# A change to a kernel

A Trainium2 kernel in raw Bass. Each change is traced through the code before it is run; then its result is given, and at the end why.

## The inputs

The reference program's inputs, by name, type and shape:

~~~text
x: float32 [2, 256, 512]
ctx_1024: float32 [2, 512, 128]
mask_SxS2_ff0: float32 [256, 512]
L0_attn_q_weight: float32 [512, 512]
L0_attn_q_scale: float32 [512]
L0_attn_k_weight: float32 [128, 512]
L0_attn_k_scale: float32 [128]
L0_attn_v_weight: float32 [128, 512]
L0_attn_v_scale: float32 [128]
L0_attn_o_weight: float32 [512, 512]
L0_attn_o_scale: float32 [512]
L0_ffn_qweight: int32 [8, 512, 16]
L0_ffn_lut4: float32 [512, 16]
L0_ffn_lut8: float32 [512, 256]
L0_ffn_bias: float32 [512]
~~~

## The kernel

This version passes the check below. Parts that the changes do not touch are left out, as marked.

~~~python
# ... lines 1 to 3 stand in the diff
F32 = mybir.dt.float32
BF16 = mybir.dt.bfloat16
I32 = mybir.dt.int32
U8 = mybir.dt.uint8
ALU = mybir.AluOpType
ACT = mybir.ActivationFunctionType
AX = mybir.AxisListType
P = 128
B, S, D = 2, 256, 512
T2 = 512
H, G, HD = 32, 8, 16
R = H // G
N = B * S
NT = N // P
DT = D // P
QT = S // P
KV = G * HD
VW = 32
Q_PART = (0, 0, 1, 1, 0, 2)
K_PART = (0, 1, 0, 1, 2, 0)
SLOTS = len(Q_PART)
KR = SLOTS * HD
MX_PARTS = 3
KRM = KR + MX_PARTS
MX_ROWS = MX_PARTS * R
HT = P // HD
EPS = 1e-5
LOWEST = -3.4e38
HUGE = 1e6
SAFE = 1e30
LUT = 16
# ... lines 35 to 38 left out
WORDS = D // BITS
UNITS = 2 * B * G
SM_RING = 3
# ... lines 42 to 61 stand in the diff
def batch(u):
    return u // G % B
def group(u):
    return u % G
def key_tiles(u):
    return (T2 if layer(u) else S) // P
def first_chunk(u):
    return sum(key_tiles(v) for v in range(u))
def fills(u):
    return R * QT if layer(u) else R
# ... lines 72 to 74 left out
    return sum(fills(v) for v in range(u))
def head_rows(g):
    return slice(g * R % HT, g * R % HT + R)
def upcoming(u):
    if u + SCORES_AHEAD < L1:
        return [(u + SCORES_AHEAD, i) for i in range(fills(u + SCORES_AHEAD))]
# ... lines 81 to 86 stand in the diff
        held = []
        for n in range(LUT // 2):
            place, after = (-1, 0) if n == 0 else free_at.pop(0)
            fills_.append((o, n, place, after))
            steps.append(("leaf", o, n, place))
            held.append((0, place))
            while len(held) > 1 and held[-1][0] == held[-2][0]:
                level, source = held.pop()
                into = held.pop()[1]
                merges += 1
                steps.append(("merge", o, level + 1, into, source))
                free_at.append((source, merges))
# ... lines 99 to 120 stand in the diff
    def side_at(c, what, t):
        SIDE[c].append((what, t))
    for b in range(B):
        for n, t in enumerate(range(b * QT, (b + 1) * QT)):
# ... lines 125 to 131 stand in the diff
            side_at(at + (5 + 2 * n) * late, "turn_x2", t)
            side_at(at + (16 + 2 * n) * late, "ffn", t)
    SIDE[first_chunk(UNITS)].sort(key=lambda s: ("norm_x2", "turn_x2", "ffn").index(s[0]))
    for o in range(DT):
# ... lines 136 to 142 stand in the diff
        def sb(name, shape, dt=F32):
            return stack.enter_context(nc.sbuf_tensor(name, shape, dt))
        def sem(name):
            return stack.enter_context(nc.semaphore(name))
        ident = sb("ident", [P, P])
        ones = sb("ones", [P, P])
# ... lines 149 to 151 left out
        woT = sb("woT", [P, DT, D])
        x = sb("x", [P, NT, D])
        O = sb("O", [P, NT, D])
        QA = sb("QA", [P, B, HT, DT, S], BF16)
        KA1 = sb("KA1", [P, G, N], BF16)
        KA2 = sb("KA2", [P, G, B * T2], BF16)
        V1 = sb("V1", [P, NT, G, VW])
        V2 = sb("V2", [P, B * T2 // P, G, VW])
        SM = sb("SM", [P, SM_RING, R * QT, T2])
        PTs = sb("PTs", [P, PT_RING, R * S])
        maskq = sb("maskq", [P, QT, T2])
        mx = sb("mx", [P, MX_RING, R * QT])
        mx_left = sb("mx_left", [P, R * QT])
        rsum = sb("rsum", [P, QT, R, 1])
        masks = sb("masks", [P, DT, PLANES, WORDS, 8], I32)
# ... lines 167 to 179 stand in the diff
        limit = sb("limit", [P, 4])
        guard_tmp = sb("guard_tmp", [P, 2, P])
# ... lines 182 to 191 left out
        wo_raw = free(1, 0, DT * D).rearrange("p (i o) -> p i o", i=DT)
# ... lines 193 to 195 left out
        kf = free(2, 2 * T2, N)
        abs_o = SM[:, 2, DT + 1:DT + 1 + D // S, 0:S]
# ... lines 198 to 204 stand in the diff
                   for flat in (O[:].rearrange("p t d -> p (t d)").bitcast(BF16), x[:].rearrange("p t d -> p (t d)").bitcast(BF16))]
        k_parts = V2[:].rearrange("p a g v -> p (a g v)").bitcast(BF16)[:, 0:3 * N].rearrange("p (s n) -> p s n", s=3)
        c_parts = free(0, 0, DT * D).bitcast(BF16)[:, 0:3 * B * T2].rearrange("p (s n) -> p s n", s=3)
        bit = masks[:].rearrange("p o c w b -> p o c (w b)").bitcast(U8).rearrange("p o c (w b k) -> p o c w k b", w=WORDS, k=4)
        OT = wkvT[:, 0, :]
        x2T = wkvT[:, 1:3, :].rearrange("p a (b n) -> p (a b) n", n=P)
# ... lines 211 to 229 stand in the diff
        ld_planes = sem("ld_planes")
        ld_x = sem("ld_x")
# ... lines 232 to 234 left out
        ld_wo = sem("ld_wo")
# ... lines 236 to 238 left out
        ld_lut = sem("ld_lut")
        const_ready = sem("const_ready")
        pool_own = sem("pool_own")
# ... lines 242 to 251 stand in the diff
        q_ready = sem("q_ready")
        q_out = sem("q_out")
        v_out = sem("v_out")
        q_split = sem("q_split")
        c_split = sem("c_split")
        v2_ready = sem("v2_ready")
# ... lines 258 to 264 stand in the diff
        a_full = sem("a_full")
        sm_ready = sem("sm_ready")
# ... lines 267 to 272 left out
        pm_free = sem("pm_free")
        ps_full = sem("ps_full")
        ps_free = sem("ps_free")
# ... lines 276 to 282 stand in the diff
        y_sent = sem("y_sent")
        block = stack.enter_context(nc.Block())
        def dma_tile(eng, dst, src, s):
            eng.dma_start(dst, src).then_inc(s, 16)
        @block.sync
        def _(sp):
# ... lines 289 to 299 left out
            def send_q(n):
                b, o0, o1 = Q_SENDS[n]
                sp.wait_ge(q_split, 2 + n)
                for s in range(SLOTS):
                    dma_tile(sp, QA[s * HD:(s + 1) * HD, b, :, o0:o1, :], q_parts[b][:, Q_PART[s], o0:o1, :], qa_ready[n])
            sp.wait_ge(q_split, 1)
# ... lines 306 to 308 left out
            sp.wait_ge(qa_ready[-1], 16 * SLOTS)
            dma_tile(sp, x[:], x_tok.rearrange("(t p) d -> p t d", p=P), ld_xn)
            sp.wait_ge(c_split, 1)
            send_k(KA2, c_parts, ka2_ready)
            sp.wait_ge(scales, 4)
            dma_tile(sp, maskq[:], mask.rearrange("(t p) k -> p t k", p=P), ld_mask)
            def rows_of_x1(b, o0, o1, ready):
# ... lines 316 to 322 stand in the diff
                rows_of_x1(b, EARLY * R * HD // P, DT, qa2_rest[b])
            for t in range(NT):
                sp.wait_ge(y_ready, t + 1)
                dma_tile(sp, out[t * P:(t + 1) * P, :], O[:, t, :], y_sent)
            sp.wait_ge(y_sent, 16 * NT)
        @block.gpsimd
        def _(pool):
            own = [0]
            def link(ins):
                own[0] += 1
                ins.then_inc(pool_own, 1)
                pool.wait_ge(pool_own, own[0])
            nc.gpsimd.memset(ones[:], 1.0)
            link(nc.gpsimd.memset(ident[:], 0.0))
            nc.gpsimd.affine_select(out=ident[:], in_=ident[:], compare_op=ALU.not_equal, fill=1.0, base=0,
                                    pattern=[[-1, P]], channel_multiplier=1).then_inc(const_ready, 1)
            link(nc.gpsimd.memset(V1[:], 0.0))
            nc.gpsimd.memset(V1[:, :, :, HD:HD + 1], 1.0).then_inc(const_ready, 1)
            pool.wait_ge(const_ready, 2)
            nc.gpsimd.memset(KA1[KR:KRM], -1.0).then_inc(const_ready, 1)
# ... lines 343 to 348 stand in the diff
                    pool.wait_ge(rows_full, u - 1)
                split_ = [mxb[:, u % 2, :, s * R:(s + 1) * R].rearrange("p q r -> p r q") for s in range(MX_PARTS)]
                whole = mx[:, u % MX_RING, :].rearrange("p (r q) -> p r q", q=QT)
                left = mx_left[:].rearrange("p (r q) -> p r q", q=QT)
                link(nc.gpsimd.tensor_copy(split_[0], whole))
# ... lines 354 to 364 stand in the diff
                link(nc.gpsimd.tensor_copy(c_parts[:, 0], cT))
                yield
# ... lines 367 to 370 left out
                nc.gpsimd.tensor_tensor(c_parts[:, 2], cT, c_parts[:, 1], ALU.subtract).then_inc(c_split, 1)
                yield
                pool.wait_ge(ka1_ready, 16 * SLOTS)
# ... lines 374 to 376 left out
                nc.gpsimd.tensor_copy(V2[:, :, :, 0:HD], cN.rearrange("p (t g d) -> p t g d", g=G, d=HD)).then_inc(v2_ready, 1)
                yield
                pool.wait_ge(signs, 3)
                pool.wait_ge(scales, 4)
# ... lines 381 to 397 stand in the diff
            def keep_x1(t):
                pool.wait_ge(x1_ready, t + 1)
                nc.gpsimd.tensor_copy(x[:, t].rearrange("p (o h d) -> p o h d", o=DT, d=HD), by_dim(O[:, t])).then_inc(x1_kept, 1)
# ... lines 401 to 407 left out
        def _(act):
            own = [0]
            def link(ins):
                own[0] += 1
                ins.then_inc(act_own, 1)
                act.wait_ge(act_own, own[0])
# ... lines 414 to 418 left out
            nc.scalar.activation(wkvT[:], wkv_raw, ACT.Sign).then_inc(signs, 1)
            act.wait_ge(ld_wq, 16)
            nc.scalar.activation(wqT[:], wq_raw, ACT.Sign).then_inc(signs, 1)
            act.wait_ge(scales, 1)
            act.wait_ge(q_ready, 1)
# ... lines 424 to 435 stand in the diff
                    act.wait_ge(pv_done, c - PT_RING + 1)
                for j in range(2):
                    act.wait_ge(t_full, 2 * c + j + 1)
                    nc.scalar.activation(PTs[:, c % PT_RING, j * 512:(j + 1) * 512], PT[:, (2 * c + j) % T_RING, :],
# ... lines 440 to 473 stand in the diff
                rows(u)
            for u in range(UNITS):
                for k in range(key_tiles(u)):
                    exps(u, k)
                    if k == 0 and u + ROWS_AHEAD < L1:
                        rows(u + ROWS_AHEAD)
                    if k == 0 and u >= 1:
# ... lines 481 to 487 stand in the diff
                side(what, t)
        @block.vector
        def _(dve):
            own = [0]
            def link(ins):
                own[0] += 1
                ins.then_inc(dve_own, 1)
                dve.wait_ge(dve_own, own[0])
            def step(ins):
                own[0] += 1
                ins.then_inc(dve_own, 1)
                value = own[0]
                yield
                dve.wait_ge(dve_own, value)
# ... lines 502 to 528 left out
                def step(ins):
                    guards[0] += 1
                    ins.then_inc(guarded, 1)
                    dve.wait_ge(guarded, guards[0])
# ... lines 533 to 583 left out
            def output_scales():
                dve.wait_ge(sums_ready, 3)
# ... lines 586 to 592 left out
            def weights():
                for n in range(Q_FIRST, len(Q_SENDS)):
                    yield from split_q(n)
                dve.wait_ge(ld_planes, 16)
# ... lines 597 to 611 stand in the diff
                        dve.wait_ge(merged, merges[0])
            merges = [0]
            def maxima(u, i):
                f = first_fill(u) + i
                dve.wait_ge(a_full, f + 1)
                if u >= MX_RING and i == 0:
                    dve.wait_ge(mx_split, min(u - MX_RING + 1, L1))
                if layer(u):
                    if u >= L1 + SM_RING:
# ... lines 621 to 637 stand in the diff
            def normalise(u):
                if u == 0:
                    for n in range(Q_FIRST):
                        dve.wait_ge(qa_ready[n], 16 * SLOTS)
                if u >= L1 and group(u) == 0:
                    dve.wait_ge(x1_kept, QT * (batch(u) + 1))
                dve.wait_ge(pm_full, u + 1)
                pm = PM[:, 0:QT * P].rearrange("p (q r v) -> p q r v", q=QT, r=R)
                ready = step(vec.reciprocal(rsum[:], pm[:, :, :, HD:HD + 1]))
                next(ready)
# ... lines 648 to 658 stand in the diff
                    ins = vec.bn_stats(stats[:, i], src[i])
                    if i == n - 1:
                        yield from step(ins)
                for i in range(n):
                    ins = vec.bn_aggr(mv[:, i], stats[:, i])
                yield from step(ins)
# ... lines 665 to 675 stand in the diff
                yield
                dve.wait_ge(ready, t + n)
            def side(what, t):
                if what == "project_o":
                    if t == 0:
                        dve.wait_ge(ld_xn, 16)
                    dve.wait_ge(ps_full, PS_USE[(what, t)] + 1)
                    guard(o_fits, HUGE, *columns(PS[:].rearrange("p (a n) -> p a n", a=1)))
                    vec.tensor_tensor(tmp[:], PS[:], x[:, t], ALU.add).then_inc(ps_free, 1)
# ... lines 685 to 708 stand in the diff
                        yield from layernorm(sums_, [x[:, t + i] for i in range(QT)], x2_ready, t)
                if what == "ffn":
                    dve.wait_ge(x2_ready, t + 1)
                    yield from step(vec.tensor_tensor(tmp[:], x[:, t], biasb[:], ALU.add))
                    dve.wait_ge(ps_full, PS_USE[(what, t)] + 1)
                    vec.tensor_tensor(tmp[:], tmp[:], ps_bank(what, t), ALU.add).then_inc(ps_free, 1)
                    yield
                    dve.wait_ge(ps_free, PS_USE[(what, t)] + 1)
# ... lines 717 to 728 left out
            for u in range(SCORES_AHEAD):
                for i in range(fills(u)):
# ... lines 731 to 741 stand in the diff
                        maxima(v, i)
                    now[0] = first_chunk(u) + k
# ... lines 744 to 757 left out
        def _(pe):
            mm = nc.tensor.matmul
            def sums(cols, total, n, ready):
                pe.wait_ge(abs_ready, ready)
                if n == 1:
                    last = mm(cols, total, ones[:, 0:1], start=True, stop=True)
                else:
                    last = mm(cols, ones[:], total, start=True, stop=True)
                return last
            pe.wait_ge(const_ready, 1)
# ... lines 768 to 770 left out
            pe.wait_ge(signs, 1)
            for i in range(DT):
                last = mm(PA[:, 0, :], wkvT[:, i, 0:KV], xT[:, i, :], start=(i == 0), stop=(i == DT - 1))
            last.then_inc(q_ready, 1)
            sums(PM[:, DT:DT + 1], abs_kv[:, 0:KV], 1, 1)
# ... lines 776 to 781 stand in the diff
                    last.then_inc(q_ready, 1)
            pe.wait_ge(signs, 2)
            project_q(0, range(1))
            pe.wait_ge(scales, 1)
            for o in range(DT):
                last = sums(PM[:, o:o + 1], abs_q[:, o * P:(o + 1) * P], 1, 2)
            mm(PM[:, B_COL:B_COL + 4], ones[:], bound[:, 0:4], start=True, stop=True).then_inc(sums_ready, 1)
# ... lines 789 to 793 left out
            last.then_inc(q_ready, 1)
            project_q(1, range(DT))
            def scores(u, i):
                f = first_fill(u) + i
                b, g = batch(u), group(u)
                if i == 0:
                    if layer(u):
                        pe.wait_ge(ka2_ready, 16 * SLOTS)
                    else:
                        pe.wait_ge(ka1_ready, 16 * SLOTS)
                        sends = [n for n, (sb_, o0, o1) in enumerate(Q_SENDS) if sb_ == b and o0 <= g * R * HD // P < o1]
                        pe.wait_ge(qa_ready[sends[0]], 16 * SLOTS)
                if layer(u) and g == 0 and i == 0:
# ... lines 807 to 822 stand in the diff
                pe.wait_ge(mx_split, u + 1)
                if u == 0:
# ... lines 825 to 833 stand in the diff
                n = 2 * c + j
                if n < T_RING:
                    pe.wait_ge(q_out, 1 + B * DT)
                else:
# ... lines 838 to 844 stand in the diff
                c = first_chunk(u) + k
                n = 2 * c + j
                pe.wait_ge(exp_done, n - T_RING + 1)
                for i in range(4 * j, 4 * j + 4):
                    if k == 0:
                        pe.wait_ge(sub_done, R * QT * (u - L1) + i // QT + (i % QT) * R + 1)
                    last = nc.tensor.transpose(PT[:, n % T_RING, (i % 4) * P:(i % 4 + 1) * P],
                                               SM[:, u % SM_RING, i, k * P:(k + 1) * P], ident[:])
                last.then_inc(t_full, 1)
            def product(u, k):
                c = first_chunk(u) + k
                pe.wait_ge(exp_done, 2 * c + 2)
# ... lines 857 to 863 stand in the diff
                for r in range(R):
                    last = mm(PO[VW * r:VW * (r + 1), 0:S], V[:, batch(u) * key_tiles(u) + k, group(u), :],
                              PTs[:, c % PT_RING, r * S:(r + 1) * S], start=(k == 0), stop=(k == key_tiles(u) - 1),
                              tile_position=(0, VW * r))
                last.then_inc(pv_done, 1)
# ... lines 869 to 878 left out
            def turn_unit(u):
# ... lines 880 to 882 left out
                else:
                    pe.wait_ge(pm_free, u)
                for q in range(QT):
                    last = nc.tensor.transpose(PM[:, q * P:(q + 1) * P], OT[:, q * P:(q + 1) * P], ident[:])
                last.then_inc(pm_full, 1)
            def side(what, t):
# ... lines 889 to 892 left out
                if what == "turn_o":
                    pe.wait_ge(pm_free, (t // QT + 1) * G)
                if what == "turn_x1":
                    pe.wait_ge(x1_ready, t + 1)
                if what == "turn_x2":
# ... lines 898 to 903 stand in the diff
                    pe.wait_ge(wo_scaled, DT)
                    pe.wait_ge(ps_free, PS_USE[("turn_o", t)] + 1)
                    for i in range(DT):
                        last = mm(PS[:], tile[:, i, :], woT[:, i, :], start=(i == 0), stop=(i == DT - 1))
                elif what == "ffn":
                    turned = ("turn_x2", t if t < NT - QT else NT - 1)
# ... lines 910 to 917 stand in the diff
            for i in range(fills(0)):
                scores(0, i)
# ... lines 920 to 928 stand in the diff
                    due = ahead[k * len(ahead) // key_tiles(u):(k + 1) * len(ahead) // key_tiles(u)]
                    for j in range(2):
                        if layer(u):
                            turn(u, k, j)
                        else:
# ... lines 934 to 952 stand in the diff
            warm(PT[:, 0], WARM[1])
            for what, t in SIDE[first_chunk(UNITS)]:
                side(what, t)
_OUT = ((B, S, D), "float32")
def kernel(**inputs):
# ... lines 958 to 977 left out
    for name, v in lay.items():
        v = np.ascontiguousarray(v)
        arrays[f"in_{name}"] = v
        args.append(nc.dram_tensor(f"in_{name}", v.shape, mybir.dt.from_np(v.dtype), kind="ExternalInput").ap())
# ... lines 982 to 985 left out
~~~

## The check

Each version is built for the chip and then run in the instruction-level simulator with its race detector on. The run must end, and the outputs must be finite and agree with the reference within bounds. A version can fail by a data race, a semaphore race, a deadlock, NaN or inf, wrong values, a read of memory that it has not written, or a refusal by the build. The simulator fills memory that was never written with NaN and refuses most reads of bytes that still belong to an earlier tile. The race detector takes semaphore waits and drains, with what follows from them, as order. Queue order serves between TensorE's matmuls and transposes, except in the row-tile case below; on another engine it does not order a compute instruction's write after an earlier compute instruction's read, whatever the distance. It also counts as data races, when nothing orders them, two engines on one PSUM bank and 32-partition quadrant, reads included; two matmuls from different row tiles of one tiling mode into one bank and quadrant; and two Pool instructions in which different Q7 cores both read or both write the same 16 partitions, the cores being counted from each operand's start partition. A wait on an engine's compute instruction covers its earlier compute instructions. Most reads of SBUF or PSUM bytes last written under another tensor's name are refused, padding included.

## Change 1, to the kernel above

~~~diff
--- before.py
+++ after.py
@@ -1,3 +1,4 @@
+import math
 from contextlib import ExitStack
 import concourse.bass as bass
 from concourse import mybir
@@ -42,20 +43,23 @@
 MX_RING = 4
 L1 = B * G
 X1_KEPT = {L1 + 9: 2, L1 + 10: 3}
-ROWS_AHEAD = 2
-SCORES_AHEAD = 3
+ROWS_AHEAD = 1
+SCORES_AHEAD = 2
 PT_RING = 3
-T_RING = 3
-Q_SENDS = ((0, 0, 1), (0, 1, 2), (0, 2, 4), (1, 0, 4))
+T_RING = 2
+A_RING = 3
+Q_SENDS = ((0, 0, 1), (0, 1, 2), (0, 2, 4), (1, 0, 2), (1, 2, 4))
 Q_FIRST = 3
-SPREAD = (((0, 2), (4, 6)), ((0, 3), (7, 10)))
+SPREAD = (((0, 2), (4, 7)), ((0, 3), (7, 10)))
 STEPS = (4, 3)
 MORE_STEPS = ((G + 1, (0, 0, 6, 0, 6, 0, 0, 0, 4, 0)),
               (2 * G + 1, (0, 0, 0, 9, 0, 0, 0, 0)),
               (3 * G + 1, (0, 0, 0, 0, 0, 0, 0, 0)))
-LAG = {"norm_x2": 0, "project_o": 1, "ffn": 1, "turn_x1": 1, "turn_o": 0, "turn_x2": 0, "turn_w": 0}
-Q_STEPS = 5
-AHEAD = 3
+LAG = {"norm_x2": 0, "project_o": 1, "ffn": 1, "turn_x1": 0, "second_x1": 0, "third_x1": 0, "turn_o": 0, "turn_x2": 0, "turn_w": 0}
+X1_PARTS = ("turn_x1", "second_x1", "third_x1")
+Q_STEPS = 13
+FIRST_LEAF = 7
+CLAMP = 2.0 ** 125
 WARM = (28, 28)
 def layer(u):
     return u // (B * G)
@@ -81,6 +85,13 @@
     if L1 <= u + 2 < UNITS:
         return [(u + 2, i) for i in range(fills(u + 2))]
     return []
+def root_scales():
+    scales_ = [1.0]
+    for _ in range(3):
+        scales_.append(-math.copysign((abs(scales_[-1]) / 2) ** (1 / 3), scales_[-1]))
+    return scales_[:0:-1]
+ROOT_SCALES = root_scales()
+ROOT_GUESS = 0x5EF9DFC0 - (1 << 31)
 def table_plan():
     steps, fills_, free_at, merges = [], [], [(i, 0) for i in range(LEAVES)], 0
     for o in range(DT):
@@ -99,22 +110,35 @@
                 held.append((level + 1, into))
     return steps, fills_
 def table_pace():
-    steps, _ = table_plan()
-    pace, left = {}, Q_STEPS + len(steps)
+    steps, leaves = table_plan()
+    merges = [n for n, step in enumerate(steps) if step[0] == "merge"]
+    slots = [(u, k) for u in range(FIRST_LEAF, L1) for k in range(1 + (u >= G + 3))] + [(u, k) for u in range(L1, UNITS) for k in (0, 2)]
+    slots = slots[:len(leaves)]
+    fill_pace = {first_chunk(u) + k: 1 for u, k in slots}
+    clamp_pace = {}
+    for u, k in slots:
+        at = (u + 2, R * QT - 1 if k else R * QT - 3)
+        clamp_pace[at] = clamp_pace.get(at, 0) + 1
+    pace, done, began = {}, -Q_STEPS, {}
     for u in range(UNITS):
         for k in range(key_tiles(u)):
+            c = first_chunk(u) + k
             busy = u in (G + 1, G + 2, G + 3) and k == 0 or layer(u) and k == 3
-            pace[first_chunk(u) + k] = n = min(left, 0 if busy else 1)
-            left -= n
-    assert left == 0
-    fill_pace, done, n = {}, -Q_STEPS, 0
-    kinds = [s[0] for s in steps]
-    for c in sorted(pace):
-        done += pace[c]
-        due = sum(k == "leaf" for k in kinds[:max(done + AHEAD, 0)])
-        fill_pace[c] = due - n
-        n = due
-    return pace, fill_pace
+            pace[c] = 0
+            if busy or done == len(merges):
+                continue
+            if done >= 0:
+                whole = sum(step[0] == "leaf" for step in steps[:merges[done]])
+                at, half = slots[whole - 1]
+                if (u, k) < (at + 1, 0) if not half else (u, k) < (at + 1, 1):
+                    continue
+                began[done + 1] = c
+            pace[c] = 1
+            done += 1
+    assert done == len(merges)
+    for (u, k), (_, _, _, freed) in zip(slots, leaves):
+        assert not freed or began[freed] < first_chunk(u) + k
+    return pace, fill_pace, clamp_pace
 def kernel_body(nc, x_tok, x_T, wq_T, wkv_T, wo_T, scales_in, v_scale, o_scale,
                 ctx, ctx_T, mask, qweight, lut4, bias, out):
     SIDE = {c: [] for c in range(first_chunk(UNITS) + 1)}
@@ -125,7 +149,8 @@
             at = first_chunk(G * (b + 1) + 1)
             side_at(at + SPREAD[b][0][n], "turn_o", t)
             side_at(at + SPREAD[b][0][n] + 1, "project_o", t)
-            side_at(at + SPREAD[b][1][n], "turn_x1", t)
+            for part, what in enumerate(X1_PARTS):
+                side_at(at + SPREAD[b][1][n] + part, what, t)
             at = first_chunk(B * G + G * (b + 1) + 1) if b < B - 1 else first_chunk(UNITS)
             late = b < B - 1
             side_at(at, "norm_x2", t)
@@ -136,7 +161,7 @@
         side_at(first_chunk(3 * G + 4) + o, "turn_w", o)
     EXTRA = {first_chunk(first) + n: count for first, counts in MORE_STEPS for n, count in enumerate(counts)}
     STEPS_LOW, FILLS_LOW = table_plan()
-    PACE, FILL_PACE = table_pace()
+    PACE, FILL_PACE, CLAMP_PACE = table_pace()
     order = [s for c in sorted(SIDE) for s in SIDE[c] if s[0] != "norm_x2"]
     PS_USE = {what: n for n, what in enumerate(order)}
     with ExitStack() as stack:
@@ -167,13 +192,18 @@
         leaf = sb("leaf", [P, LEAVES - DT, D])
         lut = sb("lut", [P, DT, LUT])
         vo_scales = maskq[:].rearrange("p q t -> p (q t)")[:, 0:KV + D]
+        clamp_high = sb("clamp_high", [P, DT, LUT // 2])
+        clamp_low = sb("clamp_low", [P, DT, LUT // 2])
+        clamp_scale = sb("clamp_scale", [P, DT, LUT // 2])
+        clamp_bias = sb("clamp_bias", [P, DT, LUT // 2])
         planes = sb("planes", [P, DT, PLANES, WORDS], I32)
         scl = sb("scl", [P, DT + 1])
         wsum = sb("wsum", [P, DT + 1])
         biasb = sb("biasb", [P, D])
         oT = sb("oT", [P, DT, P])
-        xq = sb("xq", [P, 2, DT, P])
+        tmp2 = sb("tmp2", [P, D])
         parts = sb("parts", [P, 3, DT, S], BF16)
+        minus = sb("minus", [P, P], BF16)
         tmp = sb("tmp", [P, D])
         bound = sb("bound", [P, 4])
         fits = sb("fits", [P, 2], I32)
@@ -198,7 +228,6 @@
         sv = free(2, 3 * T2, KV)
         identb = free(2, 3 * T2 + KV, P // 2).bitcast(BF16)
         mxb = free(2, 3 * T2 + KV + P // 2, QT * P).bitcast(BF16).rearrange("p (a q n) -> p a q n", a=2, q=QT)
-        mx_rows = SM[0:MX_ROWS, 2, DT, 0:S].bitcast(BF16).rearrange("p (a n) -> p a n", a=2)
         so = tmp[:]
         B_COL = 8
         q_parts = [flat[:, 0:3 * DT * S].rearrange("p (s o n) -> p s o n", s=3, o=DT)
@@ -211,19 +240,22 @@
         w_low = xT
         def place(n, o):
             return w_low[:, o] if n < 0 else wqT[:, n] if n < DT else leaf[:, n - DT]
+        def x1_part(what, t):
+            return parts[:, X1_PARTS.index(what), :, t % QT * P:(t % QT + 1) * P]
         def by_dim(row):
             return row.rearrange("p (o d h) -> p o h d", o=DT, d=HD)
         def inputs(row):
             return row.rearrange("p (w k b) -> p w k b", w=WORDS, k=4)
         w_lowT = wqT
         PT = stack.enter_context(nc.psum_tensor("PT", [P, T_RING, 512], F32))
-        PA = stack.enter_context(nc.psum_tensor("PA", [P, 2, 512], F32))
+        PA = stack.enter_context(nc.psum_tensor("PA", [P, A_RING, 512], F32))
         PO = stack.enter_context(nc.psum_tensor("PO", [P, 512], F32))
+        maxima_rows = [PO[VW * j:VW * j + MX_PARTS, S:2 * S].bitcast(BF16).rearrange("p (r n) -> p r n", r=2) for j in range(2)]
         PM = stack.enter_context(nc.psum_tensor("PM", [P, 512], F32))
         PS = stack.enter_context(nc.psum_tensor("PS", [P, 512], F32))
         def q_psum(b, o):
-            bank = 2 * b + o // 2
-            return (PS[:] if bank == 3 else PT[:, bank, :])[:, (o % 2) * S:(o % 2 + 1) * S]
+            bank = PS[:] if (b, o // 2) == (1, 0) else PT[:, 0 if b else o // 2, :]
+            return bank[:, (o % 2) * S:(o % 2 + 1) * S]
         LAST_BANKS = {("turn_x2", NT - 1): PA[:, 0], ("ffn", NT - 2): PA[:, 1], ("ffn", NT - 1): PT[:, 0]}
         def ps_bank(what, t):
             return LAST_BANKS.get((what, t), PS[:])
@@ -242,10 +274,14 @@
         dve_own = sem("dve_own")
         guarded = sem("guarded")
         act_own = sem("act_own")
-        leaf_filled = sem("leaf_filled")
+        masks_ready = sem("masks_ready")
+        clamps = sem("clamps")
+        leaf_signed = sem("leaf_signed")
+        leaf_ready = sem("leaf_ready")
         merged = sem("merged")
         signs = sem("signs")
         abs_ready = sem("abs_ready")
+        wo_sums = sem("wo_sums")
         sums_ready = sem("sums_ready")
         scales = sem("scales")
         wo_scaled = sem("wo_scaled")
@@ -258,7 +294,6 @@
         mx_split = sem("mx_split")
         rows_full = sem("rows_full")
         rows_out = sem("rows_out")
-        rows_in = [sem(f"rows_in{i}") for i in range(2)]
         qa_ready = [sem(f"qa_ready{n}") for n in range(len(Q_SENDS))]
         ka1_ready = sem("ka1_ready")
         ka2_ready = sem("ka2_ready")
@@ -276,7 +311,6 @@
         x1_ready = sem("x1_ready")
         x1_kept = sem("x1_kept")
         x2_ready = sem("x2_ready")
-        x1_split = sem("x1_split")
         qa2_first = [sem(f"qa2_first{b}") for b in range(B)]
         qa2_rest = [sem(f"qa2_rest{b}") for b in range(B)]
         y_ready = sem("y_ready")
@@ -316,7 +350,7 @@
                 for s in range(SLOTS):
                     dma_tile(sp, QA[s * HD:(s + 1) * HD, b, :, o0:o1, :], parts[:, Q_PART[s], o0:o1, :], ready)
             for b in range(B):
-                sp.wait_ge(x1_split, QT * (b + 1))
+                sp.wait_ge(ps_free, PS_USE[(X1_PARTS[-1], QT * (b + 1) - 1)] + 1)
                 sp.wait_ge(a_full, first_fill(G * (b + 1)))
                 sp.wait_ge(t_full, 2 * first_chunk(G * (b + 1)))
                 rows_of_x1(b, 0, EARLY * R * HD // P, qa2_first[b])
@@ -343,6 +377,7 @@
             pool.wait_ge(const_ready, 3)
             link(nc.gpsimd.memset(mxb, 0.0))
             nc.gpsimd.tensor_copy(identb, ident[:]).then_inc(const_ready, 1)
+            nc.gpsimd.tensor_scalar(minus[:], ident[:], -(HD ** 0.5), None, ALU.mult).then_inc(const_ready, 1)
             def split_maxima(u):
                 pool.wait_ge(sm_ready, first_fill(u + 1))
                 if u >= 2:
@@ -354,11 +389,13 @@
                 link(nc.gpsimd.tensor_tensor(left, whole, split_[0], ALU.subtract))
                 link(nc.gpsimd.tensor_copy(split_[1], left))
                 nc.gpsimd.tensor_tensor(split_[2], left, split_[1], ALU.subtract).then_inc(mx_split, 1)
-            def send_maxima(u):
-                pool.wait_ge(rows_out, u + 1)
-                b, g = batch(u), group(u)
-                dma_tile(pool, QA[KR:KRM, b, head_rows(g), g * R // HT, :], mx_rows[:, u % 2, :], rows_in[u % 2])
             def split_context():
+                pool.wait_ge(signs, 4)
+                link(nc.gpsimd.tensor_tensor(wo_raw[:, 0:2], wo_raw[:, 0:2], wo_raw[:, 2:4], ALU.add))
+                yield
+                nc.gpsimd.tensor_tensor(abs_o, wo_raw[:, 0].rearrange("p (a o) -> p a o", o=S),
+                                        wo_raw[:, 1].rearrange("p (a o) -> p a o", o=S), ALU.add).then_inc(wo_sums, 1)
+                yield
                 pool.wait_ge(ld_ctx, 32)
                 pool.wait_ge(abs_ready, 2)
                 pool.wait_ge(signs, 2)
@@ -381,17 +418,29 @@
                 for i in range(DT):
                     nc.gpsimd.tensor_tensor(woT[:, i, :], woT[:, i, :], so, ALU.mult).then_inc(wo_scaled, 1)
                     yield
+            def clamp(o, n, where):
+                clamped[0] += 1
+                pool.wait_ge(leaf_signed, clamped[0])
+                row = place(where, o)
+                nc.gpsimd.tensor_scalar(row, row, clamp_high[:, o, n:n + 1], clamp_low[:, o, n:n + 1],
+                                        ALU.min, ALU.max).then_inc(leaf_ready, 1)
+            clamped = [0]
+            leaves_left = iter(FILLS_LOW)
             def shift(u):
                 for i in range(R * QT):
                     pool.wait_ge(sm_ready, first_fill(u) + i + 1)
                     n = row_block(u, i)
                     row = SM[:, u % SM_RING, n, :]
                     nc.gpsimd.tensor_scalar(row, row, -1.0, mx[:, u % MX_RING, n:n + 1], ALU.mult, ALU.add).then_inc(sub_done, 1)
+                    for _ in range(CLAMP_PACE.get((u, i), 0)):
+                        clamp(*next(leaves_left)[:3])
             between = split_context()
             for u in range(L1):
                 split_maxima(u)
-                send_maxima(u)
-                if u >= 1:
+                for i in range(R * QT):
+                    for _ in range(CLAMP_PACE.get((u, i), 0)):
+                        clamp(*next(leaves_left)[:3])
+                for _ in range(2 * (1 <= u <= 4 or 7 <= u <= 8)):
                     next(between, None)
             for _ in between:
                 pass
@@ -424,12 +473,14 @@
             nc.scalar.activation(kf, PA[:, 0, :], ACT.Copy, scale=wsum[:, 4:5]).then_inc(q_out, 1)
             act.wait_ge(scales, 2)
             for b in range(B):
+                if b == 1:
+                    act.wait_ge(ld_wo, 16)
+                    link(nc.scalar.activation(woT[:], wo_raw, ACT.Sign))
+                    nc.scalar.activation(wo_raw, wo_raw, ACT.Abs).then_inc(signs, 2)
                 for o in range(DT):
                     act.wait_ge(q_ready, 2 + b * (DT + 1) + (o | 1))
                     nc.scalar.activation(qf[b][:, o], q_psum(b, o), ACT.Copy,
                                          scale=wsum[:, o:o + 1]).then_inc(q_out, 1)
-            act.wait_ge(ld_wo, 16)
-            nc.scalar.activation(woT[:], wo_raw, ACT.Sign).then_inc(signs, 1)
             def exps(u, k):
                 c = first_chunk(u) + k
                 if c >= PT_RING:
@@ -440,34 +491,39 @@
                                          ACT.Exp, scale=-1.0 if layer(u) else 1.0).then_inc(exp_done, 1)
             def rows(u):
                 act.wait_ge(rows_full, u + 1)
-                if u >= 2:
-                    act.wait_ge(rows_in[u % 2], 16 * (u // 2))
-                nc.scalar.activation(mx_rows[:, u % 2, :], PO[0:MX_ROWS, S:2 * S], ACT.Copy).then_inc(rows_out, 1)
+                b, g = batch(u), group(u)
+                heads = head_rows(g)
+                for j in range(2):
+                    nc.scalar.activation(QA[KR:KRM, b, heads.start + 2 * j:heads.start + 2 * j + 2, g * R // HT, :], maxima_rows[j],
+                                         ACT.Copy).then_inc(rows_out, 1)
             def unload(u):
                 act.wait_ge(pv_done, first_chunk(u + 1))
                 if u >= 1:
                     act.wait_ge(pm_full, u)
                 nc.scalar.activation(OT, PO[:, 0:S], ACT.Copy).then_inc(po_free, 1)
             def side(what, t):
-                if what not in ("turn_o", "turn_x1", "turn_x2", "turn_w"):
+                if what not in ("turn_o", "turn_x2", "turn_w") + X1_PARTS:
                     return
                 act.wait_ge(ps_full, PS_USE[(what, t)] + 1)
                 turned = ps_bank(what, t).rearrange("p (o n) -> p o n", o=DT)
                 if what in ("turn_o", "turn_x2"):
                     nc.scalar.activation(oT2[t % 2], turned, ACT.Copy).then_inc(ps_free, 1)
-                if what == "turn_x1":
-                    if t >= 2:
-                        act.wait_ge(x1_split, t - 1)
-                    nc.scalar.activation(xq[:, t % 2], turned, ACT.Copy, scale=HD ** -0.5).then_inc(ps_free, 1)
+                if what in X1_PARTS:
+                    if what == "turn_x1" and t >= QT:
+                        act.wait_ge(qa2_first[t // QT - 1], 16 * SLOTS)
+                        act.wait_ge(qa2_rest[t // QT - 1], 16 * SLOTS)
+                    nc.scalar.activation(x1_part(what, t), turned, ACT.Copy, scale=HD ** -0.5).then_inc(ps_free, 1)
                 if what == "turn_w":
                     nc.scalar.activation(w_lowT[:, :, t * P:(t + 1) * P], turned, ACT.Copy).then_inc(ps_free, 1)
             def fill(o, n, where, merges_before):
                 if where < 0 and o == 0:
-                    act.wait_ge(ld_lut, 32)
+                    act.wait_ge(clamps, 1)
+                    act.wait_ge(masks_ready, 1)
                     act.wait_ge(q_ready, 2 + B * DT)
                 if merges_before:
                     act.wait_ge(merged, merges_before)
-                nc.scalar.activation(place(where, o), lut[:, o, 2 * n:2 * n + 1].broadcast_to([P, D]), ACT.Copy).then_inc(leaf_filled, 1)
+                nc.scalar.activation(inputs(place(where, o)), bit[:, o, 0], ACT.Identity, scale=clamp_scale[:, o, n:n + 1],
+                                     bias=clamp_bias[:, o, n:n + 1]).then_inc(leaf_signed, 1)
             oT2 = (oT[:], x2T)
             fills_left = iter(FILLS_LOW)
             for u in range(ROWS_AHEAD):
@@ -481,7 +537,7 @@
                         unload(u - 1)
                     for what, t in SIDE[first_chunk(u) + k]:
                         side(what, t)
-                    for _ in range(FILL_PACE[first_chunk(u) + k]):
+                    for _ in range(FILL_PACE.get(first_chunk(u) + k, 0)):
                         fill(*next(fills_left))
             unload(UNITS - 1)
             for what, t in SIDE[first_chunk(UNITS)]:
@@ -597,15 +653,27 @@
                 for b in range(8):
                     ins = vec.tensor_scalar(masks[:, :, :, :, b], planes[:], b, 0x01010101,
                                             ALU.logical_shift_right, ALU.bitwise_and)
-                yield from step(ins)
+                    if b == 7:
+                        ins.then_inc(masks_ready, 1)
+                    if b % 2:
+                        yield
+                dve.wait_ge(masks_ready, 1)
+                dve.wait_ge(ld_lut, 32)
+                pairs = lut[:].rearrange("p o (n k) -> p o n k", k=2)
+                even, odd = pairs[:, :, :, 0], pairs[:, :, :, 1]
+                vec.tensor_tensor(clamp_high[:], even, odd, ALU.max)
+                vec.tensor_tensor(clamp_low[:], even, odd, ALU.min)
+                link(vec.tensor_tensor(clamp_bias[:], odd, even, ALU.is_ge))
+                link(vec.tensor_scalar(clamp_bias[:], clamp_bias[:], -2.0 * CLAMP, CLAMP, ALU.mult, ALU.add))
+                vec.tensor_scalar(clamp_scale[:], clamp_bias[:], -2.0, None, ALU.mult).then_inc(clamps, 1)
+                yield
+                dve.wait_ge(clamps, 1)
                 leaves = 0
                 for kind, o, n, into, *source in STEPS_LOW:
                     if kind == "leaf":
                         leaves += 1
-                        dve.wait_ge(leaf_filled, leaves)
-                        ins = vec.copy_predicated(inputs(place(into, o)), bit[:, o, 0], inputs(lut[:, o, 2 * n + 1:2 * n + 2].broadcast_to([P, D])))
-                        yield from step(ins)
                     else:
+                        dve.wait_ge(leaf_ready, leaves)
                         vec.copy_predicated(inputs(place(into, o)), bit[:, o, n], inputs(place(source[0], o))).then_inc(merged, 1)
                         merges[0] += 1
                         yield
@@ -621,17 +689,17 @@
                         dve.wait_ge(t_full, 2 * first_chunk(u - SM_RING + 1))
                     if u == L1 and i == 0:
                         dve.wait_ge(ld_mask, 16)
-                        dve.wait_ge(signs, 3)
+                        dve.wait_ge(wo_sums, 1)
                         dve.wait_ge(ka2_ready, 16 * SLOTS)
                         dve.wait_ge(v2_ready, 1)
-                        dve.wait_ge(rows_in[0], 16 * L1 // 2)
-                        dve.wait_ge(rows_in[1], 16 * L1 // 2)
+                    if u == L1 + 1 and i == 0:
+                        dve.wait_ge(rows_full, L1)
                     n = row_block(u, i)
-                    vec.tensor_tensor_reduce(SM[:, u % SM_RING, n, :], PA[:, f % 2, :], maskq[:, n % QT, :], 1.0, LOWEST,
+                    vec.tensor_tensor_reduce(SM[:, u % SM_RING, n, :], PA[:, f % A_RING, :], maskq[:, n % QT, :], 1.0, LOWEST,
                                              ALU.add, ALU.max, mx[:, u % MX_RING, n:n + 1]).then_inc(sm_ready, 1)
                     tick()
                 else:
-                    vec.tensor_reduce(mx[:, u % MX_RING, QT * i:QT * (i + 1)], PA[:, f % 2, :].rearrange("p (q k) -> p q k", q=QT),
+                    vec.tensor_reduce(mx[:, u % MX_RING, QT * i:QT * (i + 1)], PA[:, f % A_RING, :].rearrange("p (q k) -> p q k", q=QT),
                                       AX.X, ALU.max).then_inc(sm_ready, 1)
                     tick()
                     tick()
@@ -648,11 +716,9 @@
                 tick()
                 next(ready, None)
                 t = batch(u) * QT
-                for q in range(QT):
-                    ins = vec.tensor_tensor(
-                        O[:, t + q, group(u) * R * HD:(group(u) + 1) * R * HD].rearrange("p (r d) -> p r d", r=R),
-                        pm[:, q, :, 0:HD], rsum[:, q].broadcast_to([P, R, HD]), ALU.mult)
-                ins.then_inc(pm_free, 1)
+                vec.tensor_tensor(
+                    O[:, t:t + QT, group(u) * R * HD:(group(u) + 1) * R * HD].rearrange("p q (r d) -> p q r d", r=R),
+                    pm[:, :, :, 0:HD], rsum[:].broadcast_to([P, QT, R, HD]), ALU.mult).then_inc(pm_free, 1)
             def layernorm(src, dst, ready, t):
                 n = len(src)
                 for i in range(n):
@@ -665,11 +731,14 @@
                 v, y, guess, t1 = var[:, 0:n], root[:, 0, 0:n], root[:, 1, 0:n], root[:, 2, 0:n]
                 yield from step(vec.tensor_scalar(v, mv[:, 0:n, 1], EPS, None, ALU.add))
                 yield from step(vec.tensor_scalar(guess.bitcast(I32), v.bitcast(I32), 1, None, ALU.logical_shift_right))
-                yield from step(vec.tensor_scalar(y.bitcast(I32), guess.bitcast(I32), -1.0, float(0x5F3759DF), ALU.mult, ALU.add))
-                for _ in range(3):
-                    yield from step(vec.scalar_tensor_tensor(out=t1, in0=y, scalar=-0.5, in1=y, op0=ALU.mult, op1=ALU.mult))
-                    yield from step(vec.tensor_tensor(t1, t1, v, ALU.mult))
-                    yield from step(vec.scalar_tensor_tensor(out=y, in0=t1, scalar=1.5, in1=y, op0=ALU.add, op1=ALU.mult))
+                yield from step(vec.tensor_scalar(y.bitcast(I32), guess.bitcast(I32), -1.0, float(ROOT_GUESS), ALU.mult, ALU.add))
+                for scaled in ROOT_SCALES:
+                    if n == 1:
+                        yield from step(vec.scalar_tensor_tensor(out=t1, in0=y, scalar=v, in1=y, op0=ALU.mult, op1=ALU.mult))
+                    else:
+                        yield from step(vec.tensor_tensor(t1, y, v, ALU.mult))
+                        yield from step(vec.tensor_tensor(t1, t1, y, ALU.mult))
+                    yield from step(vec.scalar_tensor_tensor(out=y, in0=t1, scalar=-3.0 * scaled ** 2, in1=y, op0=ALU.add, op1=ALU.mult))
                 for i in range(n):
                     given = src[i] if len(dst[i].shape) == 2 else src[i].rearrange("p (o h d) -> p o h d", o=DT, d=HD)
                     vec.tensor_scalar(dst[i], given, mv[:, i, 0:1], y[:, i:i + 1], ALU.subtract, ALU.mult).then_inc(ready, 1)
@@ -685,24 +754,13 @@
                     yield
                     dve.wait_ge(ps_free, PS_USE[(what, t)] + 1)
                     yield from layernorm([tmp[:]], [by_dim(O[:, t])], x1_ready, t)
-                if what == "turn_x1":
-                    dve.wait_ge(ps_free, PS_USE[(what, t)] + 1)
-                    if t >= QT:
-                        dve.wait_ge(qa2_first[t // QT - 1], 16 * SLOTS)
-                        dve.wait_ge(qa2_rest[t // QT - 1], 16 * SLOTS)
-                    src = xq[:, t % 2]
-                    piece = [parts[:, s, :, t % QT * P:(t % QT + 1) * P] for s in range(3)]
-                    yield from step(vec.tensor_copy(piece[0], src))
-                    yield from step(vec.tensor_tensor(src, src, piece[0], ALU.subtract))
-                    yield from step(vec.tensor_copy(piece[1], src))
-                    yield vec.tensor_tensor(piece[2], src, piece[1], ALU.subtract).then_inc(x1_split, 1)
                 if what == "norm_x2":
                     dve.wait_ge(pm_free, B * G + (t // QT + 1) * G)
                     if t < NT - QT:
                         yield from step(vec.tensor_tensor(tmp[:], O[:, t], x[:, t], ALU.add))
                         yield from layernorm([tmp[:]], [x[:, t]], x2_ready, t)
                     elif t == NT - QT:
-                        sums_ = [tmp[:], xq[:, 0].rearrange("p o n -> p (o n)")]
+                        sums_ = [tmp[:], tmp2[:]]
                         for i in range(QT):
                             ins = vec.tensor_tensor(sums_[i], O[:, t + i], x[:, t + i], ALU.add)
                         yield from step(ins)
@@ -731,11 +789,7 @@
                     maxima(u, i)
             for u in range(UNITS):
                 ahead = upcoming(u)
-                if u == 1:
-                    dve.wait_ge(ld_wo, 16)
-                    vec.tensor_reduce(abs_o, wo_raw.rearrange("p i (a o) -> p a o i", o=S), AX.X, ALU.add,
-                                      apply_absolute_value=True).then_inc(abs_ready, 1)
-                if u == 3:
+                if u == 4:
                     output_scales()
                 for k in range(key_tiles(u)):
                     for v, i in ahead[k * len(ahead) // key_tiles(u):(k + 1) * len(ahead) // key_tiles(u)]:
@@ -776,6 +830,8 @@
             sums(PM[:, P:P + KV], abs_kv[:, KV:2 * KV], KV, 1).then_inc(sums_ready, 1)
             def project_q(b, tiles):
                 for o in tiles:
+                    if (b, o) == (1, 2):
+                        pe.wait_ge(q_out, 1 + 2)
                     for i in range(DT):
                         last = mm(q_psum(b, o), wqT[:, i, o * P:(o + 1) * P], xT[:, i, b * S:(b + 1) * S],
                                   start=(i == 0), stop=(i == DT - 1))
@@ -807,16 +863,16 @@
                     pe.wait_ge(qa2_first[b], 16 * SLOTS)
                 if layer(u) and g == EARLY and i == 0:
                     pe.wait_ge(qa2_rest[b], 16 * SLOTS)
-                if f >= 2:
-                    pe.wait_ge(sm_ready, f - 1)
+                if f >= A_RING:
+                    pe.wait_ge(sm_ready, f - A_RING + 1)
                 elif f == 0:
                     pe.wait_ge(q_out, 1)
                 if layer(u):
                     h, q = g * R + row_block(u, i) // QT, row_block(u, i) % QT
-                    last = mm(PA[:, f % 2, :], QA[0:KR, b, h % HT, h // HT, q * P:(q + 1) * P], KA2[0:KR, g, b * T2:(b + 1) * T2], start=True, stop=True)
+                    last = mm(PA[:, f % A_RING, :], QA[0:KR, b, h % HT, h // HT, q * P:(q + 1) * P], KA2[0:KR, g, b * T2:(b + 1) * T2], start=True, stop=True)
                 else:
                     for q in range(QT):
-                        last = mm(PA[:, f % 2, q * S:(q + 1) * S], QA[0:KR, b, (g * R + i) % HT, g * R // HT, q * P:(q + 1) * P],
+                        last = mm(PA[:, f % A_RING, q * S:(q + 1) * S], QA[0:KR, b, (g * R + i) % HT, g * R // HT, q * P:(q + 1) * P],
                                   KA1[0:KR, g, b * S:(b + 1) * S], start=True, stop=True)
                 last.then_inc(a_full, 1)
             def turn_maxima(u):
@@ -825,9 +881,12 @@
                     pe.wait_ge(v_out, NT)
                     pe.wait_ge(const_ready, 4)
                 else:
-                    pe.wait_ge(rows_out, u)
-                for q in range(QT):
-                    last = mm(PO[:, S + q * P:S + (q + 1) * P], mxb[:, u % 2, q, :], identb, start=True, stop=True)
+                    pe.wait_ge(rows_out, 2 * u)
+                for r in range(R):
+                    for q in range(QT):
+                        last = nc.tensor.transpose(maxima_rows[r // 2][:, r % 2, q * P:(q + 1) * P],
+                                                   mxb[:, u % 2, q, r:r + (MX_PARTS - 1) * R + 1:R], identb,
+                                                   tile_position=(0, VW * (r // 2)))
                 last.then_inc(rows_full, 1)
             def direct(u, k, j):
                 c = first_chunk(u) + k
@@ -838,7 +897,7 @@
                     pe.wait_ge(exp_done, n - T_RING + 1)
                 b, g = batch(u), group(u)
                 if k == 0 and j == 0:
-                    pe.wait_ge(rows_in[u % 2], 16 * (u // 2 + 1))
+                    pe.wait_ge(rows_out, 2 * (u + 1))
                 mm(PT[:, n % T_RING, :], KA1[0:KRM, g, b * S + k * P:b * S + (k + 1) * P],
                    QA[0:KRM, b, g * R % HT + 2 * j:g * R % HT + 2 * j + 2, g * R // HT, :], start=True, stop=True).then_inc(t_full, 1)
             def turn(u, k, j):
@@ -857,7 +916,7 @@
                 if k == 0 and u >= 1:
                     pe.wait_ge(po_free, u)
                 if k == 0 and u < L1:
-                    pe.wait_ge(rows_out, min(u + ROWS_AHEAD + 1, L1))
+                    pe.wait_ge(rows_out, 2 * min(u + ROWS_AHEAD + 1, L1))
                 V = V2 if layer(u) else V1
                 if u == B * G and k == 0:
                     pe.wait_ge(v2_ready, 1)
@@ -898,6 +957,8 @@
                     pe.wait_ge(x2_ready, t + 1)
                 if what == "turn_w":
                     pe.wait_ge(merged, (LUT // 2 - 1) * DT)
+                if what in X1_PARTS[1:]:
+                    pe.wait_ge(const_ready, 5)
                 ps_claim(what, t, n)
                 bank = ps_bank(what, t)
                 if what == "project_o":
@@ -910,8 +971,15 @@
                     pe.wait_ge(ps_free, max(PS_USE[turned], PS_USE[("turn_w", DT - 1)]) + 1)
                     for i in range(DT):
                         last = mm(bank, tile[:, i, :], w_lowT[:, i, :], start=(i == 0), stop=(i == DT - 1))
+                elif what in X1_PARTS[1:]:
+                    last = mm(bank.rearrange("p (o n) -> p o n", o=DT), minus[:], x1_part(X1_PARTS[X1_PARTS.index(what) - 1], t),
+                              start=False, stop=True, skip_group_check=True)
+                elif what == "turn_x1":
+                    for i in range(DT):
+                        last = mm(bank[:, i * P:(i + 1) * P], O[:, t, i * P:(i + 1) * P], ident[:],
+                                  start=(i == 0), stop=(i == DT - 1), is_transpose=True)
                 else:
-                    src = {"turn_o": O, "turn_x1": O, "turn_x2": x, "turn_w": w_low}[what]
+                    src = {"turn_o": O, "turn_x2": x, "turn_w": w_low}[what]
                     for i in range(DT):
                         last = nc.tensor.transpose(bank[:, i * P:(i + 1) * P], src[:, t, i * P:(i + 1) * P], ident[:])
                 last.then_inc(ps_full, 1)
@@ -920,9 +988,6 @@
             for i in range(fills(1)):
                 scores(1, i)
             turn_maxima(0)
-            for i in range(fills(2)):
-                scores(2, i)
-            turn_maxima(1)
             for u in range(UNITS):
                 ahead = upcoming(u)
                 for k in range(key_tiles(u)):
@@ -934,19 +999,23 @@
                             direct(u, k, j)
                         for v, i in due[j * len(due) // 2:(j + 1) * len(due) // 2]:
                             scores(v, i)
-                    if k >= 1:
+                    if k % 2 == 0 and k >= 2:
+                        product(u, k - 2)
                         product(u, k - 1)
-                    elif u >= 1:
+                    elif k == 0 and u >= 1:
+                        product(u - 1, key_tiles(u - 1) - 2)
                         product(u - 1, key_tiles(u - 1) - 1)
                     if k == 0 and u + ROWS_AHEAD < L1:
                         turn_maxima(u + ROWS_AHEAD)
-                    if u == 2 and k == 0:
+                    if u == 3 and k == 0:
                         pe.wait_ge(q_out, 1 + B * DT)
-                        sums(PS[:], abs_o, D, 3).then_inc(sums_ready, 1)
+                        pe.wait_ge(wo_sums, 1)
+                        mm(PS[:], ones[:], abs_o, start=True, stop=True).then_inc(sums_ready, 1)
                     if k == 1 and u >= 1:
                         turn_unit(u - 1)
                     for what, t in SIDE[first_chunk(u) + k]:
                         side(what, t)
+            product(UNITS - 1, key_tiles(UNITS - 1) - 2)
             product(UNITS - 1, key_tiles(UNITS - 1) - 1)
             turn_unit(UNITS - 1)
             pe.wait_ge(exp_done, 2 * first_chunk(UNITS))
~~~

### Trace

1. Hunks in order.
- Constants: ROWS_AHEAD 1, SCORES_AHEAD 2, T_RING 2, new A_RING 3. Q_SENDS gains a fifth entry because batch 1 is split in two. SPREAD, LAG, X1_PARTS and Q_STEPS change, and new root scales appear.
- `table_pace` is rewritten; CLAMP_PACE is new.
- SBUF: `clamp_*`, `tmp2` and `minus` are added; `xq` and `mx_rows` go.
- PSUM: PT 2, PA 3, with `maxima_rows` inside PO and a new `q_psum`.
- Semaphores: `masks_ready`, `clamps`, `leaf_signed`, `leaf_ready`, `wo_sums` are added; `rows_in`, `x1_split`, `leaf_filled` go.
- SP: the x1 send waits on `ps_free`.
- Pool: `minus`, the wo sums, `clamp`; `send_maxima` goes.
- ACT: wo Abs, `rows` straight into QA, x1 parts, leaves by Identity.
- DVE: masks in four yields, clamp constants, shorter root, one multiply in `normalise`.
- PE: ring sizes, bf16 transposes of maxima, products in pairs, x1 residuals by matmul.

2. PSUM space: 2+3+1+1+1 = 8 banks, all of them. `q_psum`: batch 0 uses PT 0 and 1; batch 1 uses PS, then PT 0. Tile (1,2) has `pe.wait_ge(q_out, 1 + 2)`, which is kf plus the two reads of PT bank 0. The first `direct` waits for q_out 9. Closed.

3. PA ring: fill f=3 waits `sm_ready` 1, the read of fill 0; f=10 waits 8, the read of fill 7. Same bank each time. `upcoming(13)` gives unit 15 and `upcoming(14)` gives 16, so no unit is lost or doubled.

4. Could maxima transposes clear PO's has_written bits inside an accumulation? The Trainium skill's PSUM page says a 2-byte transpose clears the bank's bits for the quadrants it writes. Order on PE in layer 0 at k=0: product(u-1,0), product(u-1,1), then `turn_maxima(u+1)`; nothing at k=1. The group is whole before the clear. Layer 1 has no maxima turn. Closed by `elif k == 0 and u >= 1`.

5. PO sharing with ACT. ACT at (u,0) runs exps, `rows(u+1)` (waits rows_full u+2), then `unload(u-1)`, so the read of PO follows the transposes. product(u,0) waits `rows_out` 2(u+2) and `po_free` u. Transposes of u+1 come after product(u-1,0), which waited po_free u-1. Ordered on all sides.

6. Maxima layout: columns r, r+4, r+8 of mxb give three partitions, at 0 for r=0,1 and 32 for r=2,3. The bf16 view is [3,2,256]; each write is 128 aligned elements. `rows` copies to QA[96:99], heads start+2j and the next. `direct` waits `rows_out` 2(u+1). Both column tiles share row tile 0. Values and order hold.

7. PT and product pairing. exps(u,1) in layer 0 is c=2u+1 and waits pv_done 2u-1, chunk 2u-2, issued at (u,0). In layer 1 k=3 needs product(u,0), issued at k=2. No cycle.

8. Leaves: odd ≥ even gives bias -C and scale 2C, so bit 0 gives -C, clamped to low = even, and bit 1 gives +C, clamped to odd. The other sign is symmetric. Slot (7,0) is clamped in Pool unit 9; the merge starts at unit 8 or later, when sm_ready for unit 9 is already due. Yields: masks give 4 and the constants 1; 8 remain for two `split_q` calls, whose body is left out. That fits the old 5 = 4+1.

9. Root: y = s·r gives (v·y² − 3s²)·y = −2s³ times the Newton step. Scales are −0.716, 0.735, −0.794, then 1. The guess constant is lower by 0.48 octaves with the sign bit set. Right.

10. x1 parts: transposes with `start=(i == 0)` set bits in fp32, then `minus` (−4, exact in bf16) times the earlier part is added with start=False. PS is used by nothing between: chunks 22 to 24 and 25 to 27 for batch 0. `parts` is reused only after `qa2_first` and `qa2_rest`. `const_ready` 5 covers `minus`.

11. wo sums: ACT's Sign is linked, Abs then increments `signs` by 2, reaching 4. An engine increment above 1 is unusual: the Trainium skill's overview page says compute semaphores step by 1. Whether the builder enforces it is not shown. Pool reads wo_raw after `signs` 4; `wo_sums` guards PE and slot 1 at unit 16; `rows_full` 16 guards mxb in slot 2 at unit 17.

12. The Q_SENDS split. `q_parts[1]` lies in x's bytes. Before, batch 1 was one send, n=3. Now n=3 reads o 0:2 and n=4 reads o 2:4, each with its own semaphore. SP then runs `sp.wait_ge(qa_ready[-1], 16 * SLOTS)` and `dma_tile(sp, x[:], ...)`. The index -1 is now n=4 only. Who waits for qa_ready[3] before that load?

13. Search of printed lines: `normalise(0)` waits n=0..2 only, one by one, for O. PE waits qa_ready[3] in `scores` for unit 8, issued at iteration 6. DVE's split for n=4 falls in chunks 4 to 7, before that, so no chain from qa_ready[3] reaches the x load. SP's left-out lines 306 to 308 cannot be read. The DMA page says completion is not FIFO per issuing engine, so a later DMA's semaphore does not name an earlier one in general. Both sends use 16 partitions, so the engines coincide and hardware order may in fact spare the reads, but the check counts semaphore waits as order. The write of x against the reads of send n=3 is left open.

14. Weighing. Arithmetic, rings, PO accumulation and slot reuse close. The increment by 2 is a small refusal risk. The serious finding is the x load, which overwrites the first half of `q_parts[1]` with only n=4 awaited; it would be met on any schedule, since the detector judges order rather than timing. The doubt is whether the detector treats one DMA queue as ordered. The forecast is a data race on x's bytes.

Verdict before the run: it fails with a data race (chance of passing: 40 in 100).

### Result

The version passed the check. It also gave the right result on a Trainium2 chip.

## Why change 1 passed

A near version deadlocked:

~~~text
DeadlockException: Deadlock detected!
simulate(): machine quiescent with 18 timeline(s) still parked — deadlock:
  core 0 I-1331: parked on SemWait { wait: SyncWait { sync_type: semaphore, id: 151, ant_name: Some("ps_full"), wait_mode: sem_ge_imm, wait_value: Some(23), wait_reg: None }, receive_overhead_ns: 8 }
  core 0 I-144: parked on SemWait { wait: SyncWait { sync_type: semaphore, id: 160, ant_name: Some("y_ready"), wait_mode: sem_ge_imm, wait_value: Some(1), wait_reg: None }, receive_overhead_ns: 0 }
[cut]
~~~

From that version to this one:

~~~diff
--- before.py
+++ after.py
@@ -113,5 +113,5 @@
     steps, leaves = table_plan()
     merges = [n for n, step in enumerate(steps) if step[0] == "merge"]
-    slots = [(u, 0) for u in range(FIRST_LEAF, L1)] + [(u, k) for u in range(L1, UNITS) for k in (0, 2)]
+    slots = [(u, k) for u in range(FIRST_LEAF, L1) for k in range(1 + (u >= G + 3))] + [(u, k) for u in range(L1, UNITS) for k in (0, 2)]
     slots = slots[:len(leaves)]
     fill_pace = {first_chunk(u) + k: 1 for u, k in slots}
~~~

The tightest place is the moment when the table is whole. PE runs turn_w from `first_chunk(3 * G + 4)`, unit 28 k=0, behind `pe.wait_ge(merged, (LUT // 2 - 1) * DT)`, all 28 merges.

In the near version, 32 leaves fill 9 slots in units 7 to 15 and 23 from unit 16; the last is (27, 0). Its leaf closes three merges, which `table_pace` puts no earlier than (28,0), (28,1) and (28,2). PE stops at turn_w in (28,0). DVE at (28,1) then needs the next `maxima` fills of unit 30, whose `a_full` PE has not issued, so the merges paced from there on never come. The message fits: ten PS uses per batch (20) and two `turn_x2` precede turn_w, so its first `ps_full` value is 23, the parked wait (likely ACT's). `y_ready` 1 is SP waiting downstream.

`for k in range(1 + (u >= G + 3))` doubles the slots in units 11 to 15: 14 before unit 16, 18 after, the last at (24, 2). The last merges are paced at (25,1), (25,2) and (26,0), before unit 28.

The rule, that a wait must not need work its own queue enables later, comes from the code; the message shows the deadlock.

The trace in hindsight. Step 8 checked the first slot, "Slot (7,0) is clamped in Pool unit 9", and never ran to the last one or compared it with turn_w's wait for 28 merges. Listing `slots` to the last leaf would have shown the deciding margin.

Step 12 states the change to the wait rightly; steps 13 and 14 went wrong on the x load. They assumed that awaiting only `qa_ready[-1]` leaves send n=3 unordered. Both sends leave SP in order. On the chip, each transfer of both sends reads 128 partitions and writes 16, so k should be 16 for each, and the Trainium skill's DMA page says an engine's semaphore write lands after its earlier writes. Step 13 noted that the engines coincide, then set it aside. The passing version does have this single wait, and it raised no race.

Step 11's increment by 2 was accepted by the build.

To carry over. When a change re-paces work that another engine awaits at a fixed place, run the pace to its last item and check that the producer needs nothing that the waiting engine issues after that wait.
